# A change to a kernel

A Trainium2 kernel in raw Bass. Each change is traced through the code before it is run; then its result is given, and at the end why.

## The inputs

From the reference program:

~~~python
kernel_name = 'mk_perceiver_d1_seqx_r8_3b6902'
~~~

The reference program's inputs, by name, type and shape:

~~~text
x: float32 [4, 128, 128]
ctx_1024: float32 [4, 2048, 128]
mask_BxSxS2_bk0: bool [4, 128, 2048]
L0_xattn_Wq: float32 [128, 128]
L0_xattn_bq: float32 [128]
L0_xattn_Wk: float32 [128, 128]
L0_xattn_bk: float32 [128]
L0_xattn_Wv: float32 [128, 128]
L0_xattn_bv: float32 [128]
L0_xattn_Wo: float32 [128, 128]
L0_xattn_bo: float32 [128]
L0_ffn_gate_W: float32 [128, 8]
L0_ffn_mlp_W1: float32 [4, 128, 512]
L0_ffn_mlp_b1: float32 [4, 512]
L0_ffn_mlp_W2: float32 [4, 512, 128]
L0_ffn_mlp_b2: float32 [4, 128]
L0_ffn_kan_ln_g0: float32 [4, 128]
L0_ffn_kan_ln_b0: float32 [4, 128]
L0_ffn_kan_sl_W0: float32 [4, 1024, 256]
L0_ffn_kan_sl_b0: float32 [4, 256]
L0_ffn_kan_ln_g1: float32 [4, 256]
L0_ffn_kan_ln_b1: float32 [4, 256]
L0_ffn_kan_sl_W1: float32 [4, 2048, 128]
L0_ffn_kan_sl_b1: float32 [4, 128]
~~~

## The kernel

This version passes the check below. Parts that the changes do not touch are left out, as marked.

~~~python
from contextlib import ExitStack
import concourse.bass as bass
from concourse import mybir
import numpy as np
F32 = mybir.dt.float32
I32 = mybir.dt.int32
U32 = mybir.dt.uint32
U8 = mybir.dt.uint8
ALU = mybir.AluOpType
ACT = mybir.ActivationFunctionType
AX = mybir.AxisListType.X
P = 128
B = 4
H = 8
HD = 16
VW = 32
KEYS = 2048
TILES = KEYS // P
TAIL = 4
HEAD = TILES - TAIL
CREDIT = 1
SBUFS = 3
EPS = 1e-5
NEG = 1e30
NORMS = 4
GROUPS = ((0, 0, 4), (1, 0, 3), (1, 3, 4), (2, 0, 2), (2, 2, 4), (3, 0, 2), (3, 2, 4))
EX = 8
E2 = 4
G = 8
GRID = np.linspace(-1.2, 0.2, G).astype(np.float32)
F = 512
F2 = 256
SLOTS = 160
ROUNDS = 4
ROWS = SLOTS * ROUNDS
REST = SLOTS - P
BQ, BK, G0, B0, SB0, G1, B1, SB1, MB2, MB1, NV = 0, 1, 2, 6, 10, 18, 26, 34, 38, 42, 58
C_ID, C_U, C_PM, C_IOTA, C_EOFF, C_LT, C_POW, C_TOK, NC = 0, 128, 256, 264, 264 + SLOTS, 272 + SLOTS, 336 + SLOTS, 353 + SLOTS, 357 + SLOTS
def layer(nc, x, ctxT, mask, Wqkv, Wo, rows2, gateW, KW0, KW1, MW1, MW2, vecs, consts, slots0, out):
    slot_table = nc.dram_tensor("slot_table", [ROWS * EX, 2], U32, kind="Internal").ap()
    with ExitStack() as ctx:
        def sb(name, shape, dt=F32):
            return ctx.enter_context(nc.sbuf_tensor(name, shape, dt))
        def sem(name):
            return ctx.enter_context(nc.semaphore(name))
        cst = sb("cst", [P, NC])
# ... lines 47 to 61 left out
        zeros = sb("zeros", [P, 256])
        zeros16 = zeros[:].bitcast(mybir.dt.bfloat16)
# ... lines 64 to 68 left out
        x2 = sb("x2", [P, B, P])
# ... lines 70 to 106 left out
        wden = sb("wden", [P, B])
        posm = sb("posm", [P, B, EX])
        rowid = sb("rowid", [P, B, EX])
        dtmp = sb("dtmp", [P, 2, B, EX])
        destf = sb("destf", [P, 2, B])
        dest = sb("dest", [P, 2, B], U32)
        pair = sb("pair", [P, 2, B, 2], U32)
        slot = sb("slot", [P, 2, EX, 2], U32)
        cmax = sb("cmax", [1, 1])
        over_i = sb("over_i", [1, 1], I32)
        ARENA = 31440
        arena = sb("arena", [P, ARENA])
        at = [0]
        def part(size, pattern=None, **kw):
            a = arena[:, at[0]:at[0] + size]
            at[0] += size
            return a.rearrange(pattern, **kw) if pattern else a
        S = part(SBUFS * H * TAIL * P, "p (u h k) -> p u h k", u=SBUFS, h=H)
        PT = part(2 * H * P, "p (u n) -> p u n", u=2)
        V = part(B * TAIL * H * VW, "p (b t h w) -> p b t h w", b=B, t=TAIL, h=H)
        QM = part(2 * B * P, "p (r b q) -> p r b q", r=2, b=B)
# ... lines 128 to 143 left out
        on = S[:, 1, 0]
# ... lines 145 to 153 left out
        onehot = part(4 * B * SLOTS, "p (u i s) -> p u i s", u=4, i=B)
# ... lines 155 to 160 left out
        yT = part(2 * SLOTS, "p (u s) -> p u s", u=2)
        yn = part(EX * 2 * P, "p (n j d) -> p n j d", n=EX, j=2)
        cz = part(E2 * 2, "p (n c) -> p n c", n=E2)
        cy = part(E2)
        xfT = part(B * P)
        kw1 = part(E2 * 2 * G * P, "p (e c g o) -> p e c g o", e=E2, c=2, g=G)
        ident = cst[:, C_ID:C_ID + P]
        upper = cst[:, C_U:C_U + P]
        parity = cst[:, C_PM:C_PM + 2]
        iota1 = cst[:, C_IOTA:C_IOTA + SLOTS]
        eoff = cst[:, C_EOFF:C_EOFF + EX]
        token_no = cst[:, C_TOK:C_TOK + B]
        weight = slot[:].rearrange("p j e w -> p (j e w)").bitcast(F32).rearrange("p (j e w) -> p j e w", j=2, w=2)[:, :, :, 1]
        pair_w = pair[:].rearrange("p k i w -> p (k i w)").bitcast(F32).rearrange("p (k i w) -> p k i w", k=2, w=2)[:, :, :, 1]
        powers = cst[0:1, C_POW:C_POW + B * TAIL + 1]
        lower = cst[:, C_LT:C_LT + EX * EX].rearrange("p (a b) -> p a b", a=EX)
        AA = ctx.enter_context(nc.psum_tensor("A", [P, 2048], F32))
        A = [AA[:, 0:1024], AA[:, 1024:2048]]
        BANK = [AA[:, j * 512:(j + 1) * 512] for j in range(4)]
        C = [ctx.enter_context(nc.psum_tensor(f"C{i}", [P, 512], F32)) for i in range(2)]
        D = [ctx.enter_context(nc.psum_tensor(f"D{i}", [P, 512], F32)) for i in range(2)]
        OV = D
        KV = [C, D]
        X = [C[0], C[1]]
        Z = [A[0][:, 0:512], A[0][:, 512:1024]]
        HID = [[a[:, 0:512], a[:, 512:1024]] for a in A]
        MEAN = A[1][:, 0:512]
        VAR = A[1][0:E2, 512:512 + SLOTS]
        Y = [d[:, 0:SLOTS + 1] for d in D]
        YN = X
# ... lines 191 to 260 left out
        xf_made = sem("xf_made")
# ... lines 262 to 289 left out
        hid_kept = sem("hid_kept")
# ... lines 291 to 294 left out
        y_made = sem("y_made")
        yT_kept = sem("yT_kept")
        yn_made = sem("yn_made")
        yn_kept_mlp = sem("yn_kept_mlp")
        yn_kept_kan = sem("yn_kept_kan")
        fv = sem("fv")
        slots_cleared = sem("slots_cleared")
        slots_put = sem("slots_put")
        slots_in = sem("slots_in")
        out_set = sem("out_set")
        rows_due = sem("rows_due")
        added = sem("added")
        FAR = float(1 << 20)
        def last_round_stored(eng, r):
            eng.wait_ge(added, r * (32 * EX))
        def tanh_bias(g):
            return float(-0.5 * GRID[g])
        block = ctx.enter_context(nc.Block())
        def tile_no(b, t):
            return b * TAIL + t
        LAST = (B - 1) * TAIL
        def kv_before(seq):
            return CREDIT + HEAD * (seq if seq < B else 2 * seq - B)
        def load_flags(eng):
            eng.wait_ge(word_made, 1)
            word = eng.value_load(word_i[0:1, 0:1])
            return [word & (1 << k) for k in range(B * TAIL)], word & (1 << (B * TAIL))
        def rows_kept(r, n):
            return (yn_kept_mlp if n < E2 else yn_kept_kan), r * E2 + n % E2 + 1
        def when(eng, flag, body, passed_over):
            with eng.If(flag > 0):
                body()
            with eng.Else():
                eng.drain()
                for s, n in passed_over:
                    eng.sem_inc(s, n)
        @block.sync
        def _(sp):
            sp.dma_start(xs[:], x).then_inc(x_in, 16)
            sp.dma_start(ctx_t[:, 0], ctxT[0, :, HEAD * P:]).then_inc(ctx_in[0], 16)
            sp.dma_start(cst[:], consts).then_inc(cst_in, 16)
            sp.dma_start(mask_u8[:, :, HEAD * P:], mask[:, :, HEAD * P:]).then_inc(mask_in, 16)
            sp.dma_start(mask_u8[:, :, 0:HEAD * P], mask[:, :, 0:HEAD * P]).then_inc(mask_head_in, 16)
            for b in range(1, B):
                sp.dma_start(ctx_t[:, b], ctxT[b, :, HEAD * P:]).then_inc(ctx_in[b], 16)
            sp.dma_start(gate[:], gateW).then_inc(ffn_in, 16)
            sp.dma_start(kw0[:], KW0).then_inc(ffn_in, 16)
            sp.dma_start(mw1[:], MW1).then_inc(ffn_in, 16)
            sp.dma_start(mw2[:], MW2).then_inc(ffn_in, 16)
            sp.dma_start(slot_table.rearrange("(p r) w -> p r w", p=P), slots0.rearrange("(p r) w -> p r w", p=P)).then_inc(slots_cleared, 16)
            sp.wait_ge(ones_made, 4)
            sp.dma_start(out[B * P:B * P + P, :], zeros[:, 0:P]).then_inc(out_set, 16)
            sp.dma_start(out[B * P + P:, :], zeros[0:REST, 0:P]).then_inc(out_set, 16)
            tail, head = load_flags(sp)
            def stream(first):
                for seq in range(first, first + B):
                    with sp.Fori(0, HEAD) as i:
                        sp.wait_ge(h_kv, CREDIT + i + HEAD * seq)
                        sp.wait_ge(h_biased, CREDIT + i + HEAD * seq)
                        sp.dma_start(h_ctx, ctxT[seq % B, :, bass.ds(i * P, P)]).then_inc(h_in, 16)
                        sp.dma_start(h_mask_u8, mask[:, seq % B, bass.ds(i * P, P)]).then_inc(h_in, 16)
                sp.wait_ge(h_in, 32 * HEAD * (first + B))
            for first in (0, B):
                when(sp, head, lambda: stream(first), [(h_in, 32 * HEAD * B)])
            sp.wait_ge(o_tok, B)
            sp.dma_start(kw1, KW1).then_inc(kw1_in, 16)
            sp.wait_ge(xf_made, 1)
            sp.dma_start(out[0:B * P, :].rearrange("(b q) d -> q b d", b=B), x2[:]).then_inc(out_set, 16)
            def slots_of(row):
                for j, n in ((0, P), (1, REST)):
                    sp.dma_start(slot[0:n, j].rearrange("p e w -> p (e w)"),
                                 slot_table[bass.ds(row + j * P * EX, n * EX), :].rearrange("(p e) w -> p (e w)", e=EX)).then_inc(slots_in, 16)
            sp.wait_ge(slots_put, 32 * B)
            slots_of(0)
            sp.wait_ge(over_made, 1)
            over = sp.value_load(over_i[0:1, 0:1])
            with sp.If(over > 0):
                with sp.Fori(1, ROUNDS) as r:
                    last_round_stored(sp, r)
                    slots_of(r * (SLOTS * EX))
                sp.wait_ge(added, ROUNDS * 32 * EX)
            sp.wait_ge(out_set, 48)
            sp.wait_ge(added, 32 * EX)
        @block.gpsimd
        def _(pool):
            nc.gpsimd.memset(ones[:], 1.0).then_inc(ones_made, 1)
            nc.gpsimd.memset(mhalf[:], -0.5).then_inc(ones_made, 1)
            nc.gpsimd.memset(mean_w[:], 1.0 / F2).then_inc(ones_made, 1)
            nc.gpsimd.memset(row_w[:], 0.0).then_inc(row_w_cleared, 1)
            nc.gpsimd.memset(zeros[:], 0.0).then_inc(ones_made, 1)
            def rstd_step(j):
                n, lo, hi = GROUPS[j]
                pool.wait_ge(var_ready, j + 1)
                nc.gpsimd.tensor_scalar(vare[:, n, lo:hi], mv[:, n, lo:hi, 1], EPS, None, ALU.add).then_inc(eps_added, 1)
                pool.wait_ge(eps_added, j + 1)
                nc.gpsimd.tensor_tensor(rstd[:, n, lo:hi], vare[:, n, lo:hi], mhalf[:, lo:hi], ALU.pow).then_inc(rstd_made, 1)
            pool.wait_ge(ones_made, 2)
            rstd_step(0)
            pool.wait_ge(row_w_cleared, 1)
            nc.gpsimd.memset(row_w[:].rearrange("p a b -> p (a b)")[:, 0::E2 + 1], 1.0 / F2).then_inc(row_w_made, 1)
            pool.wait_ge(mask_in, 16)
            for b in range(B):
                nc.gpsimd.tensor_scalar(mbias[:, b], mask_u8[:, b, HEAD * P:], NEG, -NEG, ALU.mult, ALU.add).then_inc(bias_made, 1)
                if b == 1:
                    for v in (V.rearrange("p b t h w -> p (b t h) w"), h_V):
                        nc.gpsimd.memset(v[:, :, HD + 1:], 0.0).then_inc(pads_made, 1)
                        nc.gpsimd.memset(v[:, :, HD:HD + 1], 1.0).then_inc(pads_made, 1)
            pool.wait_ge(flags_made, 1)
            pool.wait_ge(bias_made, B)
            nc.gpsimd.memset(oT[:, 2:], 0.0).then_inc(oT_cleared, 1)
            for b in range(B):
                if b == 0:
                    pool.wait_ge(batch_max, 1)
                for h in range(H):
                    if h % 2 == 0:
                        pool.wait_ge(scores_kept, 4 * b + h // 2 + 1)
                    s = S[:, b % SBUFS, h]
                    nc.gpsimd.tensor_scalar(s, s, mxb[:, b, h:h + 1], None, ALU.subtract).then_inc(shifted, 1)
            pool.wait_ge(wo_in, 32)
            for b in range(B):
                nc.gpsimd.tensor_tensor(xb[:, b], xs[:, b], rows[:, 1], ALU.add).then_inc(xb_made, 1)
            for j in (1, 2):
                rstd_step(j)
            pool.wait_ge(x1_made, 2)
            for t in range(B - 1):
                pool.wait_ge(term_made, 2 * t + 2)
                if t:
                    pool.wait_ge(x2_last, t)
                nc.gpsimd.tensor_tensor(x2[:, 2:4], (x2 if t else x1)[:, 2:4], prod[:, 2 * t:2 * t + 2], ALU.add).then_inc(x2_last, 1)
            for j in range(3, len(GROUPS)):
                rstd_step(j)
            pool.wait_ge(slots_cleared, 16)
            pool.wait_ge(dest_made, 1)
            for k in range(2):
                for i in range(B):
                    pool.indirect_dma_start(out=slot_table, out_offset=bass.IndirectOffsetOnAxis(ap=dest[:, k, i:i + 1], axis=0),
                                            in_=pair[:, k, i], in_offset=None).then_inc(slots_put, 16)
            def add_rows(r):
                pool.wait_ge(slots_in, r * 32 + 32)
                for n in range(EX):
                    pool.wait_ge(*rows_kept(r, n))
                    if n:
                        pool.wait_ge(added, r * (32 * EX) + 32 * n)
                    pool.sem_inc(rows_due, 1)
                    for j, m in ((0, P), (1, REST)):
                        pool.indirect_dma_start(out=out, out_offset=bass.IndirectOffsetOnAxis(ap=slot[0:m, j, n, 0:1], axis=0),
                                                in_=yn[0:m, n, j], in_offset=None, compute_op=ALU.add).then_inc(added, 16)
            pool.wait_ge(out_set, 48)
            add_rows(0)
            pool.wait_ge(over_made, 1)
            over = pool.value_load(over_i[0:1, 0:1])
            with pool.If(over > 0):
                with pool.Fori(1, ROUNDS) as r:
                    last_round_stored(pool, r)
                    add_rows(r)
        @block.scalar
        def _(act):
            for s in (h_kvkept, h_Tkept):
                act.sem_inc(s, CREDIT)
            act.dma_start(wqkv[:], Wqkv).then_inc(wqkv_in, 16)
            act.dma_start(vec[:], vecs).then_inc(vec_in, 16)
            act.dma_start(wo[:], Wo).then_inc(wo_in, 16)
            act.dma_start(rows[:], rows2.partition_broadcast(P)).then_inc(wo_in, 16)
            act.wait_ge(vec_in, 16)
            def keep_keys_values(b):
                act.wait_ge(kv_made, b + 1)
                act.activation(kT[:, b], KV[b % 2][0][:, :], ACT.Identity, bias=vec[:, BK:BK + 1], scale=1.0
                               ).then_inc(kv_kept, 1)
                act.activation(V[:, b, :, :, 0:HD], KV[b % 2][1][:, :].rearrange("p (t h w) -> p t h w", t=TAIL, h=H),
                               ACT.Copy).then_inc(kv_kept, 1)
# ... lines 465 to 474 left out
            def stream(sums):
                for b in range(B):
                    seq = b + B * sums
                    with act.Fori(0, HEAD) as i:
                        act.wait_ge(h_kv, CREDIT + i + HEAD * seq + 1)
                        act.wait_ge(h_scores, CREDIT + i + HEAD * seq)
                        act.activation(h_kT, C[0][:, 0:P], ACT.Identity, bias=vec[:, BK:BK + 1], scale=1.0
                                       ).then_inc(h_kvkept, 1)
                        if sums:
                            act.wait_ge(h_mixed, CREDIT + i + HEAD * b)
                            act.activation(h_V[:, :, 0:HD], C[0][:, P:2 * P].rearrange("p (h w) -> p h w", h=H), ACT.Copy
                                           ).then_inc(h_kvkept, 1)
                            act.wait_ge(h_vec, CREDIT + i + HEAD * seq + 1)
                            act.activation(h_S, h_S, ACT.Exp).then_inc(h_probs, 1)
                            for g in range(2):
                                act.wait_ge(h_T, CREDIT + i * 2 + 2 * HEAD * b + g + 1)
                                act.activation(h_PT[:, g * 512:(g + 1) * 512], C[g][:, :], ACT.Copy).then_inc(h_Tkept, 1)
            def exponentials(k):
                def body():
                    if k >= 2:
                        act.wait_ge(mixed, k - 1)
                    for g in range(2):
                        act.wait_ge(probsT_made, 2 * k + g + 1)
                        act.activation(PT[:, k % 2, g * 512:(g + 1) * 512], C[g][:, :], ACT.Exp).then_inc(probsT_kept, 1)
                when(act, tail[k], body, [(probsT_kept, 2)])
# ... lines 500 to 524 left out
            def ffn(r, again):
                if again:
                    last_round_stored(act, r)
                def basis0(n):
                    act.wait_ge(xe_kept, r * EX + n + 1)
                    for g in range(G):
                        if g % 4 == 0 and n >= 2:
                            act.wait_ge(sq0_made, r * 8 + 2 * (n - 2) + g // 4 + 1)
                        i = act.activation(T0[:, n % 2, g], xe[:, n], ACT.Tanh, bias=tanh_bias(g))
                        if g % 4 == 3:
                            i.then_inc(t0_made, 1)
                def hidden(m):
                    for c in range(4):
                        k = 4 * m + c
                        act.wait_ge(hid_made, r * 8 + k // 2 + 1)
                        if k == 0:
                            act.wait_ge(sq0_made, r * 8 + 8)
                        act.activation(hT[:, m, c], HID[m % 2][c // 2][:, c % 2 * SLOTS:(c % 2 + 1) * SLOTS], ACT.Gelu,
                                       bias=vec[:, MB1 + k:MB1 + k + 1], scale=1.0).then_inc(hid_kept, 1)
                def basis1(n):
                    act.wait_ge(u1_made, r * E2 + n + 1)
                    if n == 1:
                        act.wait_ge(y_made, r * EX + E2)
                    for g in range(G):
                        if g % 2 == 0 and n >= 2:
                            act.wait_ge(sq1_made, r * 16 + 4 * (n - 2) + g // 2 + 1)
                        i = act.activation(T1[:, n % 2, g], zs[:, n], ACT.Tanh, bias=tanh_bias(g))
                        if g % 2 == 1:
                            i.then_inc(t1_made, 1)
                def rows_out(n):
                    act.wait_ge(yn_made, r * EX + n + 1)
                    act.wait_ge(slots_in, r * 32 + 32)
                    act.activation(yn[:, n, 0], YN[n % 2][:, 0:P], ACT.Copy, scale=weight[:, 0, n:n + 1])
                    act.activation(yn[0:REST, n, 1], YN[n % 2][0:REST, P:2 * P], ACT.Copy, scale=weight[0:REST, 1, n:n + 1]
                                   ).then_inc(yn_kept_kan, 1)
                for n in range(E2):
                    basis0(n)
                act.wait_ge(vars_kept, r + 1)
                act.activation(var, var, ACT.Sqrt).then_inc(std_made, 1)
                for m in range(E2):
                    hidden(m)
                basis1(0)
                for n in range(E2):
                    if n + 1 < E2:
                        basis1(n + 1)
                    if n:
                        rows_out(E2 + n - 1)
                rows_out(EX - 1)
# ... lines 573 to 579 left out
        def _(pe):
# ... lines 581 to 626 left out
            def open_sums(b):
                mm(OV[b % 2][:, 0:256], zeros16[:, 0:P], zeros16[:, 0:256], start=True, stop=True, skip_group_check=True
                   ).then_inc(ov_zeroed, 1)
            def mix_heads(b, v, probsT):
                for h in range(H):
                    last = mm(OV[b % 2][VW * (h % 4):VW * (h % 4 + 1), (h // 4) * P:(h // 4 + 1) * P], v[:, h],
                              probsT[:, h * P:(h + 1) * P], start=False, stop=True, skip_group_check=True)
                return last
            def stream(sums):
                pe.wait_ge(kv_kept, 2 * B if sums else 4)
                pe.wait_ge(scores_kept, 4 * B if sums else 4)
                for b in range(B):
                    seq = b + B * sums
                    if sums:
                        if b:
                            pe.wait_ge(h_added, b)
                        open_sums(1)
                    with pe.Fori(0, HEAD) as i:
                        pe.wait_ge(h_in, i * 32 + 32 * (HEAD * seq + 1))
                        pe.wait_ge(h_kvkept, kv_before(seq) + i * (1 + sums))
                        if sums:
                            pe.wait_ge(h_Tkept, CREDIT + i * 2 + 2 * HEAD * b)
                            mm(C[0][:, 0:P], wk[:], h_ctx, start=True, stop=True)
                            mm(C[0][:, P:2 * P], h_ctx, wv[:], start=True, stop=True).then_inc(h_kv, 1)
                        else:
                            mm(C[0][:, 0:P], wk[:], h_ctx, start=True, stop=True).then_inc(h_kv, 1)
                        pe.wait_ge(h_kvkept, kv_before(seq) + i * (1 + sums) + 1 + sums)
                        pe.wait_ge(h_kept, CREDIT + i + HEAD * seq)
                        for h in range(H):
                            j = h % 4
                            last = mm(BANK[j][:, h // 4 * P:(h // 4 + 1) * P], QM[32 * j:32 * j + 32, h // 4, b], h_kT[32 * j:32 * j + 32],
                                      start=True, stop=True)
                        last.then_inc(h_scores, 1)
                        if sums:
                            pe.wait_ge(h_probs, i + HEAD * b + 1)
                            for g in range(2):
                                for j in range(4):
                                    last = nc.tensor.transpose(C[g][:, j * P:(j + 1) * P], h_S[:, 4 * g + j], ident)
                                last.then_inc(h_T, 1)
                            pe.wait_ge(h_Tkept, CREDIT + i * 2 + 2 * HEAD * b + 2)
                            mix_heads(1, h_V, h_PT).then_inc(h_mixed, 1)
                pe.wait_ge(h_kept, CREDIT + HEAD * B * (1 + sums))
# ... lines 669 to 687 left out
                def body():
                    pe.wait_ge(probsT_kept, 2 * k + 2)
                    mix_heads(b, V[:, b, t], PT[:, k % 2]).then_inc(mixed, 1)
# ... lines 691 to 700 left out
            def to_queries(b):
                pe.wait_ge(oT_kept, b + 1)
                for g in range(2):
                    n = 2 * b + g
                    last = nc.tensor.transpose(A[1][:, n * P:(n + 1) * P], oT[:, b, g * P:(g + 1) * P], ident)
                last.then_inc(o_tok, 1)
# ... lines 707 to 759 left out
            def ffn(r, again):
# ... lines 761 to 782 left out
                def means(n):
                    pe.wait_ge(z_kept, r * E2 + n + 1)
                    if n:
                        pe.wait_ge(zd_made, r * E2 + n)
                    for c in range(2):
                        last = mm(MEAN[:, 0:SLOTS], mean_w[:], zs[:, n, c], start=(c == 0), stop=(c == 1))
                    last.then_inc(mean_made, 1)
                def variances(n):
                    pe.wait_ge(zq_made, r * E2 + n + 1)
                    for c in range(2):
                        last = mm(VAR, row_w[:, n], zq[:, n, c], start=(n == 0 and c == 0), stop=(n == E2 - 1 and c == 1))
                    if n == E2 - 1:
                        last.then_inc(vars_made, 1)
                def spread(n):
                    if n == 0:
                        pe.wait_ge(inverse_made, r + 1)
                        pe.wait_ge(xe_kept, r * EX + EX)
                    if n >= 2:
                        pe.wait_ge(scaled, r * E2 + n - 1)
                    mm(X[n % 2][:, 0:SLOTS], spread_w[:, n], rsd, start=True, stop=True).then_inc(spread_made, 1)
                def up(m):
                    pe.wait_ge(xe_kept, r * EX + E2 + m + 1)
                    if m == 1:
                        pe.wait_ge(vars_kept, r + 1)
                    for c in range(4):
                        if m >= 2 and c % 2 == 0:
                            pe.wait_ge(hid_kept, r * 16 + 4 * (m - 2) + c + 2)
                        last = mm(HID[m % 2][c // 2][:, c % 2 * SLOTS:(c % 2 + 1) * SLOTS], mw1[:, m, c * P:(c + 1) * P], xe[:, E2 + m],
                                  start=True, stop=True)
                        if c % 2:
                            last.then_inc(hid_made, 1)
                def down(m):
                    if m >= 2:
                        pe.wait_ge(yT_kept, r * EX + m - 1)
                    for c in range(4):
                        pe.wait_ge(hid_kept, r * 16 + 4 * m + c + 1)
                        last = mm(Y[m % 2][:, 0:SLOTS], mw2[:, m, c], hT[:, m, c], start=(c == 0), stop=(c == 3))
                    last.then_inc(y_made, 1)
                def layer1(n):
                    pe.wait_ge(yT_kept, r * EX + E2 + n - 1)
                    for g in range(G):
                        if g == 2:
                            to_rows(E2 + n - 1)
                        if g % 2 == 0:
                            pe.wait_ge(sq1_made, r * 16 + 4 * n + g // 2 + 1)
                        for c in range(2):
                            last = mm(Y[n % 2], kw1[:, n, c, g], SQ1[:, n % 2, g, c],
                                      start=(g == 0 and c == 0), stop=(g == G - 1 and c == 1))
                    last.then_inc(y_made, 1)
                def to_rows(n):
                    pe.wait_ge(yT_kept, r * EX + n + 1)
                    if n >= 2:
                        pe.wait_ge(*rows_kept(r, n - 2))
                    else:
                        pe.wait_ge(scaled, r * E2 + E2)
                    nc.tensor.transpose(YN[n % 2][:, 0:P], yT[:, n % 2, 0:P], ident)
                    nc.tensor.transpose(YN[n % 2][0:REST, P:2 * P], yT[:, n % 2, P:SLOTS], ident).then_inc(yn_made, 1)
                gather(0)
                gather(1)
# ... lines 842 to 864 left out
                to_rows(1)
                down(3)
                to_rows(2)
                pe.wait_ge(kw1_in, 16)
                for n in range(E2):
                    layer1(n)
                to_rows(7)
            ffn(0, False)
            pe.wait_ge(over_made, 1)
            over = pe.value_load(over_i[0:1, 0:1])
            with pe.If(over > 0):
                with pe.Fori(1, ROUNDS) as r:
                    ffn(r, True)
        @block.vector
        def _(dve):
            v = nc.vector
            for s in (h_biased, h_kept, h_vec):
                dve.sem_inc(s, CREDIT)
            count = [0]
            def own(ins):
                count[0] += 1
                ins.then_inc(dv, 1)
            def own_done():
                dve.wait_ge(dv, count[0])
            def statistics(j, src):
# ... lines 890 to 893 left out
                for b in range(lo, hi):
# ... lines 895 to 898 left out
                    else:
                        i.then_inc(var_ready, 1)
            def normed(j, src, dst, made, blocks=None):
                n, lo, hi = GROUPS[j]
                own_done()
# ... lines 904 to 913 left out
            dve.wait_ge(cst_in, 16)
            v.tensor_scalar(bq2[:], parity, vec[:, BQ:BQ + 1], None, ALU.mult).then_inc(bq_made, 1)
            dve.wait_ge(mask_in, 16)
            own(v.tensor_reduce(flags[:, :, HEAD:], mask_i32[:, :, HEAD:], AX, ALU.max))
# ... lines 918 to 924 left out
            own_done()
            v.tensor_scalar(flags[:], flags[:], 0.0, None, ALU.is_gt).then_inc(flags_made, 1)
            def keep_scores(b, u):
                dve.wait_ge(scores_made, 4 * b + u + 1)
# ... lines 929 to 952 left out
            def spread(ap, n):
                return ap.unsqueeze(2).broadcast_to([P, H, n])
            def stream(sums):
                for b in range(B):
                    seq = b + B * sums
                    with dve.Fori(0, HEAD) as i:
                        dve.wait_ge(h_in, i * 32 + 32 * (HEAD * seq + 1))
                        dve.wait_ge(h_vec, CREDIT + i + HEAD * seq)
                        v.tensor_scalar(h_bias, h_mask_u8, NEG, -NEG, ALU.mult, ALU.add).then_inc(h_biased, 1)
                        dve.wait_ge(h_scores, CREDIT + i + HEAD * seq + 1)
                        dve.wait_ge(h_biased, CREDIT + i + HEAD * seq + 1)
                        if sums:
                            dve.wait_ge(h_T, CREDIT + i * 2 + 2 * HEAD * b)
                        v.tensor_tensor(h_S.rearrange("p (r j) k -> p j r k", r=2),
                                        AA[:, :].rearrange("p (j r k) -> p j r k", j=4, k=P)[:, :, 0:2],
                                        h_bias.unsqueeze(1).unsqueeze(1).broadcast_to([P, 4, 2, P]), ALU.add).then_inc(h_kept, 1)
                        dve.wait_ge(h_kept, CREDIT + i + HEAD * seq + 1)
                        if sums:
                            v.tensor_tensor(h_S, h_S, spread(mxb[:, b], P), ALU.subtract).then_inc(h_vec, 1)
                        else:
                            v.tensor_reduce(mxt[:], h_S, AX, ALU.max).then_inc(h_max, 1)
                            dve.wait_ge(h_max, i + HEAD * b + 1)
                            v.tensor_tensor(mxh[:, b], mxh[:, b], mxt[:], ALU.max).then_inc(h_vec, 1)
                    if sums:
                        dve.wait_ge(h_mixed, CREDIT + HEAD * (b + 1))
                        v.tensor_tensor(oT[:, b], oT[:, b], OV[1][:, 0:256], ALU.add).then_inc(h_added, 1)
# ... lines 979 to 1006 left out
            def reciprocals(lo, hi):
                dve.wait_ge(o_tok, hi)
                otok = A[1][:, lo * 256:hi * 256]
                own(v.tensor_scalar(den[:, lo:hi], otok.rearrange("p (b h w) -> p b h w", h=H, w=VW)[:, :, :, HD], 0.5, None, ALU.max))
                own_done()
                own(v.reciprocal(rden[:, lo:hi], den[:, lo:hi]))
# ... lines 1013 to 1020 left out
            def skip_wiped(lo, hi):
                dve.wait_ge(wo_in, 32)
                own_done()
                for b in range(lo, hi):
                    v.scalar_tensor_tensor(on[:, b * P:(b + 1) * P], rows[:, 0], notwipe[:, b:b + 1], on[:, b * P:(b + 1) * P],
                                           ALU.mult, ALU.add).then_inc(on_made, 1)
# ... lines 1027 to 1078 left out
            for i in range(2):
                normed(3 + i, x2, xf, xf_made)
                dve.wait_ge(xf_made, 2 * i + 2)
                statistics(5 + i, xf)
            normed(5, xf, xln, xln_made)
# ... lines 1084 to 1086 left out
            own_done()
            v.tensor_tensor(lgd[:], lg, lgm[:].unsqueeze(2).broadcast_to([P, B, EX]), ALU.subtract).then_inc(lg_ready, 1)
            normed(6, xf, xln, xln_made, (2,))
            dve.wait_ge(lg_exp, 1)
# ... lines 1091 to 1100 left out
            own_done()
            v.tensor_scalar(sel[:], rank[:], 1.5, None, ALU.is_lt).then_inc(sel_made, 1)
            own(v.memset(cum[:, 0], 0.0))
            dve.wait_ge(sel_made, 1)
# ... lines 1105 to 1119 left out
            def route_weights():
                own(v.tensor_reduce(cmax[:], D[1][0:1, 64:64 + EX], AX, ALU.max))
                own_done()
                v.tensor_scalar(over_i[:], cmax[:], float(SLOTS), None, ALU.is_gt).then_inc(over_made, 1)
                own(v.scalar_tensor_tensor(dtmp[:, 0], sel[:], -FAR, rowid[:], ALU.mult, ALU.add))
                own(v.tensor_tensor(dtmp[:, 1], rowid[:], sel[:], ALU.mult))
                own_done()
                own(v.tensor_reduce(destf[:, 0], dtmp[:, 0], AX, ALU.min))
                own(v.tensor_reduce(destf[:, 1], dtmp[:, 1], AX, ALU.max))
                own_done()
                own(v.tensor_scalar(dest[:, 0], destf[:, 0], FAR, None, ALU.add))
                own(v.tensor_copy(dest[:, 1], destf[:, 1]))
                own(v.tensor_copy(pair[:, :, :, 0], token_no.unsqueeze(1).broadcast_to([P, 2, B])))
                own(v.tensor_tensor(mask_k[:, 1], dtmp[:, 1], destf[:, 1].unsqueeze(2).broadcast_to([P, B, EX]), ALU.is_equal))
                own_done()
                own(v.tensor_tensor(mask_k[:, 0], sel[:], mask_k[:, 1], ALU.subtract))
                own_done()
                own(v.tensor_tensor(wtmp[:], mask_k[:], lge[:].unsqueeze(1).broadcast_to([P, 2, B, EX]), ALU.mult))
                own_done()
# ... lines 1139 to 1143 left out
                own_done()
                v.tensor_tensor(pair_w, wsum[:], wden[:].unsqueeze(1).broadcast_to([P, 2, B]), ALU.mult).then_inc(dest_made, 1)
            def ffn(r, again, off):
                mine = [0]
                def step(ins):
                    mine[0] += 1
                    ins.then_inc(fv, 1)
                def step_done(back=0):
                    dve.wait_ge(fv, off + (mine[0] - back))
# ... lines 1153 to 1156 left out
                def choose(n):
                    e = E2 + n if n < E2 else n - E2
                    if n >= 4:
                        dve.wait_ge(gathered, r * EX + n - 3)
                    for i in range(B):
                        v.tensor_scalar(onehot[:, n % 4, i], iota1, posm[:, i, e:e + 1], None, ALU.is_equal
                                        ).then_inc(onehot_made, 1)
# ... lines 1164 to 1171 left out
                def squares0(n, gs=(0, 4)):
                    for g in gs:
                        dve.wait_ge(t0_made, r * 8 + 2 * n + g // 4 + 1)
                        if n >= 2 and g == 0:
                            dve.wait_ge(z_made, r * E2 + n - 1)
                        t = T0[:, n % 2, g:g + 4]
                        v.tensor_tensor(SQ0[:, n % 2, g:g + 4, 0:SLOTS], t, t, ALU.mult).then_inc(sq0_made, 1)
# ... lines 1179 to 1185 left out
                def centre(n):
                    dve.wait_ge(mean_made, r * E2 + n + 1)
                    v.tensor_tensor(zd[:, n], zs[:, n], MEAN[:, 0:SLOTS].unsqueeze(1).broadcast_to([P, 2, SLOTS]), ALU.subtract
                                    ).then_inc(zd_made, 1)
                    dve.wait_ge(zd_made, r * E2 + n + 1)
                    v.tensor_tensor(zq[:, n], zd[:, n], zd[:, n], ALU.mult).then_inc(zq_made, 1)
                def keep_vars():
                    dve.wait_ge(vars_made, r + 1)
                    v.tensor_scalar(var, VAR, EPS, None, ALU.add).then_inc(vars_kept, 1)
                def invert():
                    dve.wait_ge(std_made, r + 1)
                    v.reciprocal(rsd, var).then_inc(inverse_made, 1)
                def scale(n):
                    dve.wait_ge(spread_made, r * E2 + n + 1)
                    v.tensor_tensor(zq[:, n], zd[:, n], X[n % 2][:, 0:SLOTS].unsqueeze(1).broadcast_to([P, 2, SLOTS]), ALU.mult
                                    ).then_inc(scaled, 1)
# ... lines 1202 to 1234 left out
                def rows_out(n):
                    dve.wait_ge(yn_made, r * EX + n + 1)
                    dve.wait_ge(slots_in, r * 32 + 32)
                    v.tensor_scalar(yn[:, n, 0], YN[n % 2][:, 0:P], weight[:, 0, n:n + 1], None, ALU.mult)
                    v.tensor_scalar(yn[0:REST, n, 1], YN[n % 2][0:REST, P:2 * P], weight[0:REST, 1, n:n + 1], None, ALU.mult
                                    ).then_inc(yn_kept_mlp, 1)
# ... lines 1241 to 1290 left out
                keep_y(6)
                keep_y(7)
                return mine[0]
            own_done()
            steps = ffn(0, False, 0)
            over = dve.value_load(over_i[0:1, 0:1])
            with dve.If(over > 0):
                with dve.Fori(1, ROUNDS) as r:
                    assert ffn(r, True, r * (steps + 1) - 1) == steps + 1
def constants():
    c = np.zeros((P, NC), np.float32)
    p = np.arange(P)
    c[:, C_ID:C_ID + P] = np.eye(P)
    c[:, C_U:C_U + P] = p[:, None] < p[None, :]
    c[:, C_PM:C_PM + 2] = float(HD) ** -0.5 * (p[:, None] // HD % 2 == np.arange(2)[None, :])
    c[:, C_IOTA:C_IOTA + SLOTS] = 1 + np.arange(SLOTS)
    c[:, C_EOFF:C_EOFF + EX] = np.arange(EX)
    c[:, C_TOK:C_TOK + B] = p[:, None] + P * np.arange(B)[None, :]
    e = np.arange(EX)
    c[:, C_POW:C_POW + B * TAIL + 1] = 2.0 ** np.arange(B * TAIL + 1)
    c[:, C_LT:C_LT + EX * EX] = (e[None, :] < e[:, None]).reshape(-1)
    return c
def arrays_of(i):
    def a(name):
        return np.asarray(i[name])
    order = np.arange(P).reshape(2, 4, HD).transpose(1, 0, 2).reshape(P)
    rows = [a("L0_xattn_bq")[order].reshape(1, P), a("L0_xattn_bk")[order].reshape(1, P), a("L0_ffn_kan_ln_g0"), a("L0_ffn_kan_ln_b0"),
            a("L0_ffn_kan_sl_b0").reshape(-1, P), a("L0_ffn_kan_ln_g1").reshape(-1, P), a("L0_ffn_kan_ln_b1").reshape(-1, P),
            a("L0_ffn_kan_sl_b1"), a("L0_ffn_mlp_b2"), a("L0_ffn_mlp_b1").reshape(-1, P)]
    return {
        "x": a("x").transpose(1, 0, 2),
        "ctxT": a("ctx_1024").transpose(0, 2, 1),
        "mask": a("mask_BxSxS2_bk0").transpose(1, 0, 2),
        "Wqkv": np.stack([a("L0_xattn_Wq")[:, order], a("L0_xattn_Wk")[:, order], a("L0_xattn_Wv")], 1),
        "Wo": a("L0_xattn_Wo"),
        "rows2": np.stack([a("L0_xattn_bv"), a("L0_xattn_bo")]),
        "gateW": a("L0_ffn_gate_W"),
        "KW0": a("L0_ffn_kan_sl_W0").reshape(E2, P, G, F2).transpose(1, 0, 2, 3),
        "KW1": a("L0_ffn_kan_sl_W1").reshape(E2, 2, P, G, P).transpose(2, 0, 1, 3, 4),
        "MW1": a("L0_ffn_mlp_W1").transpose(1, 0, 2),
        "MW2": a("L0_ffn_mlp_W2").reshape(E2, 4, P, P).transpose(2, 0, 1, 3),
        "vecs": np.concatenate(rows, 0).T,
        "consts": constants(),
        "slots0": np.stack([B * P + np.arange(ROWS * EX) // EX % SLOTS, np.zeros(ROWS * EX)], 1).astype(np.uint32),
    }
def build(nc, arrays):
    args = []
    for name, value in arrays.items():
        args.append(nc.dram_tensor(name, value.shape, mybir.dt.from_np(value.dtype), kind="ExternalInput").ap())
    out = nc.dram_tensor("out", (B * P + SLOTS, P), F32, kind="ExternalOutput").ap()
    args[2] = args[2].bitcast(U8) if args[2].dtype != U8 else args[2]
    layer(nc, *args, out)
def kernel(**inputs):
    import concourse.bacc as bacc
    from concourse.bass_utils import run_bass_kernel_spmd
    arrays = {k: np.ascontiguousarray(v) for k, v in arrays_of(inputs).items()}
    nc = bacc.Bacc("TRN2", target_bir_lowering=False, num_devices=1)
    build(nc, arrays)
    r = run_bass_kernel_spmd(nc, [arrays], core_ids=[0])
    return r.results[0]["out"][0:B * P].reshape(B, P, P)
~~~

## The check

Each version is built for the chip and then run in the instruction-level simulator with its race detector on. The run must end, and the outputs must be finite and agree with the reference within bounds. A version can fail by a data race, a semaphore race, a deadlock, NaN or inf, wrong values, a read of memory that it has not written, or a refusal by the build. The simulator fills memory that was never written with NaN and refuses most reads of bytes that still belong to an earlier tile. The race detector takes semaphore waits and drains, with what follows from them, as order. Queue order serves between TensorE's matmuls and transposes, except in the row-tile case below; on another engine it does not order a compute instruction's write after an earlier compute instruction's read, whatever the distance. It also counts as data races, when nothing orders them, two engines on one PSUM bank and 32-partition quadrant, reads included; two matmuls from different row tiles of one tiling mode into one bank and quadrant; and two Pool instructions in which different Q7 cores both read or both write the same 16 partitions, the cores being counted from each operand's start partition. A wait on an engine's compute instruction covers its earlier compute instructions. Most reads of SBUF or PSUM bytes last written under another tensor's name are refused, padding included.

## Change 1, to the kernel above

~~~diff
--- before.py
+++ after.py
@@ -34,10 +34,12 @@
 ROUNDS = 4
 ROWS = SLOTS * ROUNDS
 REST = SLOTS - P
+SENT = 6
 BQ, BK, G0, B0, SB0, G1, B1, SB1, MB2, MB1, NV = 0, 1, 2, 6, 10, 18, 26, 34, 38, 42, 58
-C_ID, C_U, C_PM, C_IOTA, C_EOFF, C_LT, C_POW, C_TOK, NC = 0, 128, 256, 264, 264 + SLOTS, 272 + SLOTS, 336 + SLOTS, 353 + SLOTS, 357 + SLOTS
-def layer(nc, x, ctxT, mask, Wqkv, Wo, rows2, gateW, KW0, KW1, MW1, MW2, vecs, consts, slots0, out):
-    slot_table = nc.dram_tensor("slot_table", [ROWS * EX, 2], U32, kind="Internal").ap()
+C_ID, C_U, C_PM, C_IOTA, C_EOFF, C_LT, C_POW, NC = 0, 128, 256, 264, 264 + SLOTS, 272 + SLOTS, 336 + SLOTS, 353 + SLOTS
+def layer(nc, x, ctxT, mask, Wqkv, Wo, rows2, gateW, KW0, KW1, MW1, MW2, vecs, consts, slots0, pairs0, tokens, out):
+    slot_table = nc.dram_tensor("slot_table", [ROWS * EX, 4], U32, kind="Internal").ap()
+    y_table = nc.dram_tensor("y_table", [2 * B * P + EX * SLOTS, P], F32, kind="Internal").ap()
     with ExitStack() as ctx:
         def sb(name, shape, dt=F32):
             return ctx.enter_context(nc.sbuf_tensor(name, shape, dt))
@@ -110,8 +112,9 @@
         dtmp = sb("dtmp", [P, 2, B, EX])
         destf = sb("destf", [P, 2, B])
         dest = sb("dest", [P, 2, B], U32)
-        pair = sb("pair", [P, 2, B, 2], U32)
-        slot = sb("slot", [P, 2, EX, 2], U32)
+        pair = sb("pair", [P, 2, B, 4], U32)
+        slot = sb("slot", [P, 2, EX, 4], U32)
+        token_row = sb("token_row", [P, B * P])
         cmax = sb("cmax", [1, 1])
         over_i = sb("over_i", [1, 1], I32)
         ARENA = 31440
@@ -164,14 +167,19 @@
         cy = part(E2)
         xfT = part(B * P)
         kw1 = part(E2 * 2 * G * P, "p (e c g o) -> p e c g o", e=E2, c=2, g=G)
+        onehot_flat = onehot.rearrange("p u i s -> p (u i s)")
+        yg = onehot_flat[:, 0:2 * B * P].rearrange("p (k n) -> p k n", k=2)
+        fin = onehot_flat[:, 2 * B * P:3 * B * P]
+        own_slot = part(2 * 2 * B * P, "p (e j t) -> p e j t", e=2, j=2)
         ident = cst[:, C_ID:C_ID + P]
         upper = cst[:, C_U:C_U + P]
         parity = cst[:, C_PM:C_PM + 2]
         iota1 = cst[:, C_IOTA:C_IOTA + SLOTS]
         eoff = cst[:, C_EOFF:C_EOFF + EX]
-        token_no = cst[:, C_TOK:C_TOK + B]
-        weight = slot[:].rearrange("p j e w -> p (j e w)").bitcast(F32).rearrange("p (j e w) -> p j e w", j=2, w=2)[:, :, :, 1]
-        pair_w = pair[:].rearrange("p k i w -> p (k i w)").bitcast(F32).rearrange("p (k i w) -> p k i w", k=2, w=2)[:, :, :, 1]
+        slot_f = slot[:].rearrange("p j e w -> p (j e w)").bitcast(F32).rearrange("p (j e w) -> p j e w", j=2, w=4)
+        weight = slot_f[:, :, :, 1]
+        token_of = slot_f[:, :, :, 2]
+        pair_w = pair[:].rearrange("p k i w -> p (k i w)").bitcast(F32).rearrange("p (k i w) -> p k i w", k=2, w=4)[:, :, :, 1]
         powers = cst[0:1, C_POW:C_POW + B * TAIL + 1]
         lower = cst[:, C_LT:C_LT + EX * EX].rearrange("p (a b) -> p a b", a=EX)
         AA = ctx.enter_context(nc.psum_tensor("A", [P, 2048], F32))
@@ -298,15 +306,24 @@
         yn_kept_mlp = sem("yn_kept_mlp")
         yn_kept_kan = sem("yn_kept_kan")
         fv = sem("fv")
+        pair_in = sem("pair_in")
         slots_cleared = sem("slots_cleared")
         slots_put = sem("slots_put")
         slots_in = sem("slots_in")
-        out_set = sem("out_set")
+        own_slot_made = sem("own_slot_made")
+        rows_cleared = sem("rows_cleared")
         rows_due = sem("rows_due")
-        added = sem("added")
+        y_stored = sem("y_stored")
+        y_stored_more = sem("y_stored_more")
+        round_stored = sem("round_stored")
+        y_back = sem("y_back")
+        combined = sem("combined")
+        combined_kept = sem("combined_kept")
+        fin_made = sem("fin_made")
+        out_done = sem("out_done")
         FAR = float(1 << 20)
         def last_round_stored(eng, r):
-            eng.wait_ge(added, r * (32 * EX))
+            eng.wait_ge(round_stored, r)
         def tanh_bias(g):
             return float(-0.5 * GRID[g])
         block = ctx.enter_context(nc.Block())
@@ -342,9 +359,11 @@
             sp.dma_start(mw1[:], MW1).then_inc(ffn_in, 16)
             sp.dma_start(mw2[:], MW2).then_inc(ffn_in, 16)
             sp.dma_start(slot_table.rearrange("(p r) w -> p r w", p=P), slots0.rearrange("(p r) w -> p r w", p=P)).then_inc(slots_cleared, 16)
+            sp.dma_start(pair[:], pairs0).then_inc(pair_in, 16)
+            sp.dma_start(token_row[:], tokens.partition_broadcast(P)).then_inc(pair_in, 16)
             sp.wait_ge(ones_made, 4)
-            sp.dma_start(out[B * P:B * P + P, :], zeros[:, 0:P]).then_inc(out_set, 16)
-            sp.dma_start(out[B * P + P:, :], zeros[0:REST, 0:P]).then_inc(out_set, 16)
+            sp.dma_start(y_table[0:2 * B * P, :].rearrange("(p r) w -> p r w", p=P), zeros[:, 0:P].unsqueeze(1).broadcast_to([P, 2 * B, P])
+                         ).then_inc(rows_cleared, 16)
             tail, head = load_flags(sp)
             def stream(first):
                 for seq in range(first, first + B):
@@ -358,8 +377,6 @@
                 when(sp, head, lambda: stream(first), [(h_in, 32 * HEAD * B)])
             sp.wait_ge(o_tok, B)
             sp.dma_start(kw1, KW1).then_inc(kw1_in, 16)
-            sp.wait_ge(xf_made, 1)
-            sp.dma_start(out[0:B * P, :].rearrange("(b q) d -> q b d", b=B), x2[:]).then_inc(out_set, 16)
             def slots_of(row):
                 for j, n in ((0, P), (1, REST)):
                     sp.dma_start(slot[0:n, j].rearrange("p e w -> p (e w)"),
@@ -368,13 +385,20 @@
             slots_of(0)
             sp.wait_ge(over_made, 1)
             over = sp.value_load(over_i[0:1, 0:1])
+            sp.wait_ge(y_stored, 32 * SENT)
             with sp.If(over > 0):
+                sp.wait_ge(combined, 1)
                 with sp.Fori(1, ROUNDS) as r:
                     last_round_stored(sp, r)
                     slots_of(r * (SLOTS * EX))
-                sp.wait_ge(added, ROUNDS * 32 * EX)
-            sp.wait_ge(out_set, 48)
-            sp.wait_ge(added, 32 * EX)
+                sp.wait_ge(round_stored, ROUNDS)
+            for k in range(2):
+                sp.dma_start(yg[:, k].rearrange("p (b d) -> p b d", b=B),
+                             y_table[k * B * P:(k + 1) * B * P, :].rearrange("(b q) d -> q b d", b=B)).then_inc(y_back, 16)
+            for i in range(2):
+                sp.wait_ge(fin_made, i + 1)
+                sp.dma_start(out[:, 2 * i:2 * i + 2], fin[:, 2 * i * P:2 * (i + 1) * P].rearrange("p (b d) -> p b d", b=2)).then_inc(out_done, 16)
+            sp.wait_ge(out_done, 32)
         @block.gpsimd
         def _(pool):
             nc.gpsimd.memset(ones[:], 1.0).then_inc(ones_made, 1)
@@ -429,24 +453,33 @@
                 for i in range(B):
                     pool.indirect_dma_start(out=slot_table, out_offset=bass.IndirectOffsetOnAxis(ap=dest[:, k, i:i + 1], axis=0),
                                             in_=pair[:, k, i], in_offset=None).then_inc(slots_put, 16)
-            def add_rows(r):
-                pool.wait_ge(slots_in, r * 32 + 32)
-                for n in range(EX):
-                    pool.wait_ge(*rows_kept(r, n))
-                    if n:
-                        pool.wait_ge(added, r * (32 * EX) + 32 * n)
-                    pool.sem_inc(rows_due, 1)
-                    for j, m in ((0, P), (1, REST)):
-                        pool.indirect_dma_start(out=out, out_offset=bass.IndirectOffsetOnAxis(ap=slot[0:m, j, n, 0:1], axis=0),
-                                                in_=yn[0:m, n, j], in_offset=None, compute_op=ALU.add).then_inc(added, 16)
-            pool.wait_ge(out_set, 48)
-            add_rows(0)
+            pool.wait_ge(slots_in, 32)
+            for e in range(SENT, EX):
+                for j, n in ((0, P), (1, REST)):
+                    nc.gpsimd.tensor_scalar(own_slot[0:n, e - SENT, j], token_row[0:n, :], token_of[0:n, j, e:e + 1], None, ALU.is_equal
+                                            ).then_inc(own_slot_made, 1)
+            def scatter_rows(n, stored):
+                for j, m in ((0, P), (1, REST)):
+                    pool.indirect_dma_start(out=y_table, out_offset=bass.IndirectOffsetOnAxis(ap=slot[0:m, j, n, 0:1], axis=0),
+                                            in_=yn[0:m, n, j], in_offset=None).then_inc(stored, 16)
+            pool.wait_ge(rows_cleared, 16)
+            for n in range(SENT):
+                pool.wait_ge(*rows_kept(0, n))
+                scatter_rows(n, y_stored)
             pool.wait_ge(over_made, 1)
             over = pool.value_load(over_i[0:1, 0:1])
             with pool.If(over > 0):
+                pool.wait_ge(y_stored, 32 * SENT)
+                pool.sem_inc(round_stored, 1)
                 with pool.Fori(1, ROUNDS) as r:
                     last_round_stored(pool, r)
-                    add_rows(r)
+                    pool.wait_ge(slots_in, r * 32 + 32)
+                    for n in range(EX):
+                        pool.wait_ge(*rows_kept(r, n))
+                        pool.sem_inc(rows_due, 1)
+                        scatter_rows(n, y_stored_more)
+                    pool.wait_ge(y_stored_more, r * (32 * EX))
+                    pool.sem_inc(round_stored, 1)
         @block.scalar
         def _(act):
             for s in (h_kvkept, h_Tkept):
@@ -868,11 +901,28 @@
                 pe.wait_ge(kw1_in, 16)
                 for n in range(E2):
                     layer1(n)
+                def combine(e, j):
+                    pe.wait_ge(own_slot_made, 2 * (e - SENT) + j + 1)
+                    pe.wait_ge(*rows_kept(r, e))
+                    m = REST if j else P
+                    for i in range(B):
+                        last = mm(A[0][:, i * P:(i + 1) * P], own_slot[0:m, e - SENT, j, i * P:(i + 1) * P], yn[0:m, e, j],
+                                  start=False, stop=True, skip_group_check=True)
+                    return last
+                if not again:
+                    pe.wait_ge(hid_kept, 16)
+                    mm(A[0][:, 0:B * P], zeros16[:, 0:P], zeros16[:, 0:B * P], start=True, stop=True, skip_group_check=True)
+                    combine(6, 0)
                 to_rows(7)
+                if not again:
+                    combine(6, 1)
+                    combine(7, 0)
+                    combine(7, 1).then_inc(combined, 1)
             ffn(0, False)
             pe.wait_ge(over_made, 1)
             over = pe.value_load(over_i[0:1, 0:1])
             with pe.If(over > 0):
+                pe.wait_ge(combined_kept, 1)
                 with pe.Fori(1, ROUNDS) as r:
                     ffn(r, True)
         @block.vector
@@ -1129,7 +1179,7 @@
                 own_done()
                 own(v.tensor_scalar(dest[:, 0], destf[:, 0], FAR, None, ALU.add))
                 own(v.tensor_copy(dest[:, 1], destf[:, 1]))
-                own(v.tensor_copy(pair[:, :, :, 0], token_no.unsqueeze(1).broadcast_to([P, 2, B])))
+                dve.wait_ge(pair_in, 32)
                 own(v.tensor_tensor(mask_k[:, 1], dtmp[:, 1], destf[:, 1].unsqueeze(2).broadcast_to([P, B, EX]), ALU.is_equal))
                 own_done()
                 own(v.tensor_tensor(mask_k[:, 0], sel[:], mask_k[:, 1], ALU.subtract))
@@ -1294,9 +1344,24 @@
             own_done()
             steps = ffn(0, False, 0)
             over = dve.value_load(over_i[0:1, 0:1])
+            x2_flat = x2[:].rearrange("p b d -> p (b d)")
             with dve.If(over > 0):
+                dve.wait_ge(combined, 1)
+                v.tensor_tensor(x2_flat, x2_flat, A[0][:, 0:B * P], ALU.add).then_inc(combined_kept, 1)
                 with dve.Fori(1, ROUNDS) as r:
                     assert ffn(r, True, r * (steps + 1) - 1) == steps + 1
+                v.memset(A[0][:, 0:B * P], 0.0).then_inc(combined_kept, 1)
+                dve.wait_ge(combined_kept, 2)
+            own_done()
+            dve.wait_ge(y_back, 32)
+            own(v.tensor_tensor(fin[:], yg[:, 0], x2_flat, ALU.add))
+            own_done()
+            own(v.tensor_tensor(fin[:], yg[:, 1], fin[:], ALU.add))
+            own_done()
+            dve.wait_ge(combined, 1)
+            for i in range(2):
+                half = fin[:, 2 * i * P:2 * (i + 1) * P]
+                v.tensor_tensor(half, half, A[0][:, 2 * i * P:2 * (i + 1) * P], ALU.add).then_inc(fin_made, 1)
 def constants():
     c = np.zeros((P, NC), np.float32)
     p = np.arange(P)
@@ -1305,11 +1370,15 @@
     c[:, C_PM:C_PM + 2] = float(HD) ** -0.5 * (p[:, None] // HD % 2 == np.arange(2)[None, :])
     c[:, C_IOTA:C_IOTA + SLOTS] = 1 + np.arange(SLOTS)
     c[:, C_EOFF:C_EOFF + EX] = np.arange(EX)
-    c[:, C_TOK:C_TOK + B] = p[:, None] + P * np.arange(B)[None, :]
     e = np.arange(EX)
     c[:, C_POW:C_POW + B * TAIL + 1] = 2.0 ** np.arange(B * TAIL + 1)
     c[:, C_LT:C_LT + EX * EX] = (e[None, :] < e[:, None]).reshape(-1)
     return c
+def slot_rows(row, token):
+    r = np.zeros((len(row), 4), np.uint32)
+    r[:, 0] = row
+    r[:, 2] = np.asarray(token, np.float32).view(np.uint32)
+    return r
 def arrays_of(i):
     def a(name):
         return np.asarray(i[name])
@@ -1331,15 +1400,17 @@
         "MW2": a("L0_ffn_mlp_W2").reshape(E2, 4, P, P).transpose(2, 0, 1, 3),
         "vecs": np.concatenate(rows, 0).T,
         "consts": constants(),
-        "slots0": np.stack([B * P + np.arange(ROWS * EX) // EX % SLOTS, np.zeros(ROWS * EX)], 1).astype(np.uint32),
+        "slots0": slot_rows(2 * B * P + np.arange(ROWS * EX) % (EX * SLOTS), np.full(ROWS * EX, -1.0)),
+        "pairs0": slot_rows(np.arange(2 * B * P), np.arange(2 * B * P) % (B * P)).reshape(2, B, P, 4).transpose(2, 0, 1, 3),
+        "tokens": np.arange(B * P, dtype=np.float32).reshape(1, B * P),
     }
 def build(nc, arrays):
     args = []
     for name, value in arrays.items():
         args.append(nc.dram_tensor(name, value.shape, mybir.dt.from_np(value.dtype), kind="ExternalInput").ap())
-    out = nc.dram_tensor("out", (B * P + SLOTS, P), F32, kind="ExternalOutput").ap()
+    out = nc.dram_tensor("out", (B, P, P), F32, kind="ExternalOutput").ap()
     args[2] = args[2].bitcast(U8) if args[2].dtype != U8 else args[2]
-    layer(nc, *args, out)
+    layer(nc, *args, out.rearrange("b q d -> q b d"))
 def kernel(**inputs):
     import concourse.bacc as bacc
     from concourse.bass_utils import run_bass_kernel_spmd
@@ -1347,4 +1418,4 @@
     nc = bacc.Bacc("TRN2", target_bir_lowering=False, num_devices=1)
     build(nc, arrays)
     r = run_bass_kernel_spmd(nc, [arrays], core_ids=[0])
-    return r.results[0]["out"][0:B * P].reshape(B, P, P)
+    return r.results[0]["out"]
~~~

### Trace

1. The hunks in order.
- Constants: `SENT = 6`; `C_TOK` dropped, `NC` shrinks by 4. `slot_table` rows go from 2 to 4 words; DRAM `y_table` [2304, 128] is new.
- `pair`, `slot` widen to 4 words; `token_row` [P, 512] is new.
- Arena: `yg`, `fin` are views of `onehot`; `own_slot` takes 2048 more floats; `weight`, `pair_w` are restrided; `token_of` is new.
- Semaphores: `out_set`, `added` go; `pair_in`, `own_slot_made`, `rows_cleared`, `y_stored`, `y_stored_more`, `round_stored`, `y_back`, `combined`, `combined_kept`, `fin_made`, `out_done` come. `last_round_stored` waits on `round_stored`.
- SP: two new loads, clearing of `y_table`, no store of `x2`, a read back into `yg`, stores from `fin`.
- Pool: one-hots for experts 6 and 7, plain scatters in place of accumulates.
- PE: `combine` into `A[0][:, 0:512]`. DVE: `pair_in` wait, final sums. Host: `slots0`, `pairs0`, `tokens`, output shape.

2. Routing table. `pairs0` reshaped to (2, B, P, 4) and transposed gives `pair[p, k, i]` the row k*512 + i*128 + p and the token i*128 + p. First: 0, 0. Middle, k=1, i=0, p=0: row 512, token 0. Last: row 1023, token 511. `slot_rows` stores the token as fp32 bits, and `token_of` reads word 2 as F32. Empty slots have token -1, which equals nothing in 0..511, and weight 0. Their rows are 1024 + index % 1280, at most 2303, inside `y_table`'s 1024 + 1280 = 2304 rows. One round covers 1280 consecutive indices, so its padding rows are distinct.

3. Who writes `pair` and `token_row` before use? SP loads both on `pair_in`. DVE waits for 32, both in full, before `pair_w` is written, so that write cannot be overwritten by the load. Pool scatters after `dest_made`. Pool reads `token_row` after `slots_in` 32, which follows `slots_put`, `dest_made` and the `pair_in` wait. Ordered.

4. Does the clearing of `y_table` match its source? 1024 rows over 128 partitions is 8 rows each; the source is broadcast [P, 8, P]. `ones_made` 4 counts `ones`, `mhalf`, `mean_w` and `zeros`. Pool waits `rows_cleared` 16 before the first scatter. Token rows not scattered therefore read as zero.

5. Pool one-hots. For e=6, j=0: 128 partitions; j=1: 32; then e=7. Every operand is in SBUF and starts at partition 0, so each Q7 core stays on its own partitions. The four increments match `2 * (e - SENT) + j + 1` = 1, 2, 3, 4 in `combine`. Nothing in front of them waits on expert output, so PE cannot be held in a cycle here.

6. Does `own_slot` fit the arena? `ARENA = 31440` is unchanged and 2048 floats are added after `kw1`. The parts in the omitted lines, and any reset of `at[0]`, decide the end offset. The total cannot be formed; it stays an open risk of a build refusal, not a finding. Outside the arena `token_row` adds 2048 bytes per partition and the widened tables 192.

7. PSUM bank of `combine`. `A[0][:, 0:512]` is the bank of `HID[0][0]` and `Z[0]`. Could ScalarE still read it? `pe.wait_ge(hid_kept, 16)` is all sixteen GELU reads of round 0. `layer1` uses D and `to_rows` uses C. The zero matmul has `start=True`, M=128 and 512 columns; `zeros16` has 512 bf16 columns. By the Trainium skill's PSUM page it clears the bank's bits and sets them on the written columns, so `start=False` products add. Between them only C[1] is written, by `to_rows(7)`. The j=1 product has K=32 at row tile 0, the others K=128, so no two row tiles of one mode meet.

8. Counts and cycles there. `combine(6, 0)` needs `yn_kept_kan` 3. ScalarE's loop gives rows 4, 5, 6 at n = 1, 2, 3; row 6 needs `yn_made` 7, issued inside `layer1(3)`, already behind PE. `combine(7, ...)` needs 4, after `to_rows(7)`. No cycle. The product is own_slot[slot, token] transposed times yn[slot, d], giving token rows; block i is batch i, as in `x2`.

9. Non-overflow end. Pool scatters n = 0..5: 12 DMAs, 192 on `y_stored`; SP waits 32 * 6 = 192, the total, so no partial count serves. `yg` covers onehot 0..1023, `fin` 1024..1535, of 2560. Are old onehot readers finished? The 192 follows kept rows, which follow the expert inputs and PE's gathers; queue order and waits carry through. `y_back` 32 is also the total. DVE then adds `yg[0]`, `x2`, `yg[1]`, with `own_done()` between, waits `combined` and adds the PSUM halves, one PSUM input each. SP waits `fin_made` 1 and 2, then `out_done` 32.

10. Overflow path, ROUNDS = 4. Pool posts `round_stored` 1 after 192, then 2, 3, 4 after `y_stored_more` 256, 512, 768. SP waits 1, 2, 3 in the loop and 4 after it. May SP overwrite `slot` while experts 6 and 7 of round 0 still need it? `sp.wait_ge(combined, 1)` follows their weighting and the one-hots. May PE destroy the sum? DVE folds it into `x2` and PE waits `combined_kept` 1. After round 3 DVE zeroes the bank; DVE's `keep_y` follows `down`, which follows round 3's GELU reads. `combined_kept` 2 orders the memset before the final read. The in-place write of `x2` follows `xf_made` 4, covering its DVE normalisation reads.

11. ScalarE has no `combined` wait. Can round 1 overwrite `yn[6]` under PE? Its KAN rows wait `yn_made`, which PE issues after round 0's products. Closed.

12. `rows_due` is no longer incremented in round 0. No printed line waits on it; omitted parts of `ffn` could. With DVE's omitted round-start wait, this does not ground a verdict.

13. `tokens.partition_broadcast(P)` starts from shape (1, 512), possibly giving [P, 1, 512] against `token_row[:]` of [P, 512]; `rows2` shows the same call on two dims. Elements and their order agree; whether the builder wants equal ranks is not shown. The Trainium skill does not say.

14. Weighing. No certain fault was traced. The riskiest new access is `combine` into the former HID bank, closed by `pe.wait_ge(hid_kept, 16)`; the reuse of onehot by `yg` is closed by `sp.wait_ge(y_stored, 32 * SENT)`. What remains is arena space and the rank of one DMA source, both build matters. The forecast is a pass.

Verdict before the run: it passes the check (chance of passing: 75 in 100).

### Result

The version passed the check. It also gave the right result on a Trainium2 chip.

## Why change 1 passed

A near version failed with a data race:

~~~text
RaceCondition: Single-core race (core 0)
WRITE(y_table) without proper synchronization with prior op WRITE(y_table) that updates y_stored to 16, but this WRITE only waited on y_stored >= 0. Both are SDMA packets (numbered per (queue, engine) ring, over the whole run, in the order their producers registered them): prior is packet #8 on SWDGE queue 0 (qPoolDynamic) engine 12; current is packet #10 on SWDGE queue 0 (qPoolDynamic) engine 12: same ring (engine 12), but no packet from #8 up to (not including) #10 carries DMB or WB, and a bit on the later packet itself orders nothing before it. Remedy: DMB or WB on the earlier packet (or on [cut]
[cut]
~~~

From that version to this one (the hunks that bear on the fault; 4 others are left out):

~~~diff
--- before.py
+++ after.py
@@ -40,5 +40,5 @@
 def layer(nc, x, ctxT, mask, Wqkv, Wo, rows2, gateW, KW0, KW1, MW1, MW2, vecs, consts, slots0, pairs0, tokens, out):
     slot_table = nc.dram_tensor("slot_table", [ROWS * EX, 4], U32, kind="Internal").ap()
-    y_table = nc.dram_tensor("y_table", [2 * B * P + SLOTS, P], F32, kind="Internal").ap()
+    y_table = nc.dram_tensor("y_table", [2 * B * P + EX * SLOTS, P], F32, kind="Internal").ap()
     with ExitStack() as ctx:
         def sb(name, shape, dt=F32):
@@ -456,16 +459,17 @@
                     nc.gpsimd.tensor_scalar(own_slot[0:n, e - SENT, j], token_row[0:n, :], token_of[0:n, j, e:e + 1], None, ALU.is_equal
                                             ).then_inc(own_slot_made, 1)
-            def scatter_rows(r, n):
+            def scatter_rows(n, stored):
                 for j, m in ((0, P), (1, REST)):
                     pool.indirect_dma_start(out=y_table, out_offset=bass.IndirectOffsetOnAxis(ap=slot[0:m, j, n, 0:1], axis=0),
-                                            in_=yn[0:m, n, j], in_offset=None).then_inc(y_stored, 16)
+                                            in_=yn[0:m, n, j], in_offset=None).then_inc(stored, 16)
             pool.wait_ge(rows_cleared, 16)
             for n in range(SENT):
                 pool.wait_ge(*rows_kept(0, n))
-                scatter_rows(0, n)
+                scatter_rows(n, y_stored)
             pool.wait_ge(over_made, 1)
             over = pool.value_load(over_i[0:1, 0:1])
             with pool.If(over > 0):
-                pool.sem_inc(y_stored, 32 * (EX - SENT))
+                pool.wait_ge(y_stored, 32 * SENT)
+                pool.sem_inc(round_stored, 1)
                 with pool.Fori(1, ROUNDS) as r:
                     last_round_stored(pool, r)
@@ -902,8 +908,9 @@
                     for i in range(B):
                         last = mm(A[0][:, i * P:(i + 1) * P], own_slot[0:m, e - SENT, j, i * P:(i + 1) * P], yn[0:m, e, j],
-                                  start=(e == SENT and j == 0), stop=(e == EX - 1 and j == 1), skip_group_check=True)
+                                  start=False, stop=True, skip_group_check=True)
                     return last
                 if not again:
                     pe.wait_ge(hid_kept, 16)
+                    mm(A[0][:, 0:B * P], zeros16[:, 0:P], zeros16[:, 0:B * P], start=True, stop=True, skip_group_check=True)
                     combine(6, 0)
                 to_rows(7)
@@ -1394,5 +1401,5 @@
         "vecs": np.concatenate(rows, 0).T,
         "consts": constants(),
-        "slots0": slot_rows(2 * B * P + np.arange(ROWS * EX) // EX % SLOTS, np.full(ROWS * EX, -1.0)),
+        "slots0": slot_rows(2 * B * P + np.arange(ROWS * EX) % (EX * SLOTS), np.full(ROWS * EX, -1.0)),
         "pairs0": slot_rows(np.arange(2 * B * P), np.arange(2 * B * P) % (B * P)).reshape(2, B, P, 4).transpose(2, 0, 1, 3),
         "tokens": np.arange(B * P, dtype=np.float32).reshape(1, B * P),
~~~

The easiest place to break was the set of Pool scatters into `y_table`. `scatter_rows` no longer waits between experts, so all twelve round 0 DMAs may be in flight together. Two DMAs on one queue that write the same bytes are not ordered by it, even on one engine; this is in both the message and the Trainium skill's DMA page. The scatters are therefore safe only if no row is named twice.

Real rows are unique by `pairs0`. Empty slots are kept apart by `np.arange(ROWS * EX) % (EX * SLOTS)`. Slot s of expert e gets row 1024 + 8s + e, which gives 1280 distinct rows per round, and `y_table` has 2304 rows.

The near version used `// EX % SLOTS`, so every expert's empty slot s named row 1024 + s. Its message reports two writes to `y_table` on one ring, the prior one taking `y_stored` to 16. The eight `slots_put` scatters would be packets #0 to #7, so #8 is likely expert 0, j=0, and #10 likely expert 1, j=0.

The kernel before the change also shared padding rows, but `pool.wait_ge(added, r * (32 * EX) + 32 * n)` separated its experts.

The near version's `start=(e == SENT and j == 0)` was a second danger. Four column blocks in one bank would each clear the bits (PSUM page), so the next product on each of the first three blocks would overwrite its sum. The zero matmul with `start=False` products prevents this. Its effect in the near version is not shown, since the reported failure is the race.

The trace in hindsight. Step 2 decided it: "One round covers 1280 consecutive indices, so its padding rows are distinct". It did not say that this replaces the removed wait on `added`. Steps 9 and 14 never name write against write between experts, and step 14 ranks other accesses as the riskiest. Step 7 closes the accumulation hazard correctly. Steps 6, 12 and 13, and the `keep_y` part of step 10, rested on left-out lines or builder behaviour. The pass settles that the arena space and the `partition_broadcast` source are accepted, and that the dropped round 0 `rows_due` increment does no harm on the path that ran. Whether the overflow path was run is not shown.

To carry over. When accumulating scatters with a wait between them become plain scatters in flight together, compute every destination row, the padding rows of empty slots included, and check that none repeats across the unordered DMAs.
